# A change to a kernel

A Trainium2 kernel in Tile for eight cores. Each change is traced through the code before it is run; then its result is given, and at the end why.

## The inputs

From the reference program:

~~~python
kernel_name = 'mk_cond_resid_d2_seqx_r2_08221c'
~~~

The reference program's inputs, by name, type and shape, before any split over the cores:

~~~text
x: bfloat16 [4, 1024, 1024]
cond_2048: bfloat16 [4, 1024]
L0_cond_W_emb: bfloat16 [1024, 2048]
L0_cond_b_emb: bfloat16 [2048]
L0_cond_g_norm: bfloat16 [1024]
L0_cond_W_qkv: bfloat16 [1024, 3072]
L0_cond_g_q: bfloat16 [64]
L0_cond_g_k: bfloat16 [64]
L0_cond_W_out: bfloat16 [1024, 1024]
L1_cond_b: bfloat16 [1024]
~~~

## The kernel

This version passes the check below.

~~~python
import concourse.bass as bass
import concourse.tile as tile
from concourse import mybir
from concourse.libnrt import PhysicalAddress, get_dma_mask_from_physical, logical_to_physical_core_id
from concourse.masks import make_identity
BF = mybir.dt.bfloat16
F32 = mybir.dt.float32
A = mybir.AluOpType
AF = mybir.ActivationFunctionType
POOL = mybir.EngineType.Pool
SP = mybir.EngineType.SP
ALL = ("core_a", "core_b", "hbm")
PAIR = ("core_a", "core_b")
def input_shard_spec():
    return {
        "x": (PAIR, None, None),
        "L0_cond_W_emb": (None, ALL),
        "L0_cond_W_out": (None, "hbm"),
        "L1_cond_b": ("hbm",),
    }
def _target(arm, r):
    base = arm.logical - arm.logical % 8
    phys = logical_to_physical_core_id(base + r, arm.node_id_4)
    pa = PhysicalAddress.from_phys(phys, node_id=arm.node_id_4)
    return pa, get_dma_mask_from_physical(arm.pa.phys, phys)
def kernel(tc, ins, outs):
    nc = tc.nc
    x, cond = ins["x"], ins["cond_2048"]
    We, be = ins["L0_cond_W_emb"], ins["L0_cond_b_emb"]
    gn, Wqkv = ins["L0_cond_g_norm"], ins["L0_cond_W_qkv"]
    gq, gk = ins["L0_cond_g_q"], ins["L0_cond_g_k"]
    Wo, b1 = ins["L0_cond_W_out"], ins["L1_cond_b"]
    out = outs[0]
    pieces = [(0, 4), (512, 2), (768, 1), (896, 1)]
    gath = [nc.dram_tensor(f"gath{i}", [8, 128, n, 512], BF, kind="Internal") for i, (_, n) in enumerate(pieces)]
    qb = [(0, 512), (512, 256), (768, 256)]
    trips = [(0, 0, 4), (1, 0, 4), (2, 0, 3), (2, 3, 4)]
    pid = nc.partition_id()
    half = pid & 1
    ENG = mybir.EngineType
    with (
        tc.sbuf_pool(name="sb", bufs=1) as sb,
        tc.sbuf_pool(name="wk", bufs=2) as wk,
        tc.sbuf_pool(name="pt", bufs=3) as pt,
        tc.psum_pool(name="psS", bufs=2) as psS,
        tc.psum_pool(name="psA", bufs=4) as psA,
        tc.manual_schedule(engines={ENG.PE, ENG.Activation, ENG.DVE, ENG.Pool, ENG.SP}),
    ):
        ident = sb.tile([128, 128], BF, name="ident")
        rows = [sb.tile([128, 128], BF, name=f"rows{i}") for i in range(2)]
        We_s = sb.tile([128, 8, 256], BF, name="We_s")
        xt = [sb.tile([128, 1024], BF, name=f"xt{i}") for i in range(8)]
        W_s = [[sb.tile([128, 8, 256], BF, name=f"W{i}{j}") for j in range(2)] for i in range(2)]
        Wv = sb.tile([128, 8, 512], BF, name="Wv")
        Wo_s = [sb.tile([128, 4, 512], BF, name=f"Wo{i}") for i in range(2)]
        b1_s = sb.tile([128, 512], BF, name="b1_s")
        oT = [sb.tile([128, 4, n], BF, name=f"oT{i}") for i, (_, n) in enumerate(qb)]
        peer = [sb.tile([128, p1 - p0, qb[b][1]], BF, name=f"peer{i}") for i, (b, p0, p1) in enumerate(trips)]
        ssr = sb.tile([128, 8, 2], F32, name="ssr")
        ost = [sb.tile([128, n, 512], BF, name=f"ost{i}") for i, (_, n) in enumerate(pieces)]
        for t in rows:
            nc.vector.memset(t[:], 0.0)
        nc.scalar.dma_start(out=rows[0][0:32, :], in_=cond[:, :].rearrange("b (k c) -> (b k) c", c=128))
        nc.sync.dma_start(out=We_s[:], in_=We[:, :].rearrange("(k p) c -> p k c", p=128))
        nc.scalar.dma_start(out=rows[1][0:16, :], in_=be[:].rearrange("(r c) -> r c", c=128))
        nc.scalar.dma_start(out=rows[1][16:24, :], in_=gn[:].rearrange("(r c) -> r c", c=128))
        for w, g in enumerate((gq, gk)):
            nc.scalar.dma_start(
                out=rows[1][24 + w : 25 + w, :].rearrange("a (d c) -> a d c", d=2),
                in_=g[:].rearrange("(a d c) -> a d c", a=1, d=1).broadcast_to([1, 2, 64]),
            )
        nc.scalar.preload_act_table_set("natural_log_exp_and_others")
        xr = x[0, :, :].rearrange("(n p) d -> p n d", p=128)
        Wr = Wqkv[:, :].rearrange("(k p) c -> p k c", p=128)
        for i in range(4):
            nc.sync.dma_start(out=xt[i][:], in_=xr[:, i, :])
        for w in (1, 0):
            nc.sync.dma_start(out=W_s[w][0][:], in_=Wr[:, :, bass.ds(half * 512 + 1024 * w, 256)])
        for i in range(4, 8):
            nc.sync.dma_start(out=xt[i][:], in_=xr[:, i, :])
        nc.sync.dma_start(out=Wv[:], in_=Wr[:, :, bass.ds(half * 512 + 2048, 512)])
        for w in range(2):
            nc.sync.dma_start(out=W_s[w][1][:], in_=Wr[:, :, bass.ds(half * 512 + 1024 * w + 256, 256)])
        nc.sync.dma_start(
            out=Wo_s[0][:], in_=Wo[bass.ds(half * 512, 512), :].rearrange("(k p) c -> p k c", p=128)
        )
        nc.sync.dma_start(
            out=Wo_s[1][:], in_=Wo[bass.ds(512 - half * 512, 512), :].rearrange("(k p) c -> p k c", p=128)
        )
        nc.sync.dma_start(out=b1_s[:], in_=b1[:].rearrange("(a c) -> a c", a=1).broadcast_to([128, 512]))
        make_identity(nc, ident[:])
        e6 = sb.tile([128, 1], F32, name="e6")
        nc.vector.memset(e6[:], 1e-6)
        with tc.collective(
            replica_groups=[list(range(8))],
            shared_outs=[ssr[:], *[t[:] for t in peer], *[t[:, :, :, :] for t in gath]],
            sems=9,
        ) as cc:
            cps = psA.tile([128, 128], BF, name="cps", tag="acc")
            nc.tensor.transpose(cps[:], rows[0][:], ident[:])
            condT = sb.tile([128, 8, 4], BF, name="condT")
            nc.vector.tensor_copy(condT[:], cps[:, 0:32].rearrange("p (b k) -> p k b", b=4))
            eps = psA.tile([128, 2, 4], F32, name="eps", tag="acc")
            for c in range(2):
                for k in range(8):
                    nc.tensor.matmul(
                        eps[:, c, :],
                        We_s[:, k, 128 * c : 128 * c + 128],
                        condT[:, k, :],
                        start=(k == 0),
                        stop=(k == 7),
                    )
            ssm = sb.tile([128, 2, 4, 2], F32, name="ssm")
            nc.vector.tensor_copy(ssm[:], eps[:].unsqueeze(3).broadcast_to([128, 2, 4, 2]))
            inc = cc.remote_dma_broadcast_einops(
                ssr[:],
                ssm[:].rearrange("p c b d -> p c (b d)"),
                remote_sem=cc.sems[0],
                rearrange="R p c S -> S p R c",
            )
            cc.wait_inc(cc.sems[0], inc, acquire=[ssr[:]])
            ssx = sb.tile([128, 8], F32, name="ssx")
            rx = sb.tile([128, 8], F32, name="rx")
            xnT = sb.tile([128, 8, 1024], BF, name="xnT")
            dg = {}
            def x_stats(i):
                scr = wk.tile([128, 1024], BF, name="scr", tag=f"scr{i % 2}", bufs=1)
                if i % 2 == 0:
                    nc.scalar.activation(scr[:], xt[i][:], AF.Square, accum_out=ssx[:, i : i + 1])
                else:
                    nc.vector.scalar_tensor_tensor(
                        scr[:], xt[i][:], 1.0, xt[i][:], A.mult, A.mult, accum_out=ssx[:, i : i + 1]
                    )
            def x_rms(i):
                sl = slice(i, i + 1)
                nc.scalar.activation(rx[:, sl], ssx[:, sl], AF.Ln, scale=1.0 / 1024, bias=e6[:])
                nc.scalar.activation(rx[:, sl], rx[:, sl], AF.Exp, scale=-0.5)
                dg[i] = wk.tile([128, 128], BF, name=f"dg{i}", tag="dg", bufs=8)
                nc.vector.tensor_scalar(dg[i][:], ident[:], rx[:, sl], None, A.mult)
            def x_tr(ps, i, db):
                c = 128 * (i % 4)
                nc.tensor.matmul(
                    ps[:, c : c + 128], xt[i][:, 128 * db : 128 * db + 128], dg[i][:], start=True, stop=True
                )
            def x_mod(ps, th, db):
                dst = xnT[:, db, 512 * th : 512 * th + 512]
                if db % 2 == 0:
                    nc.vector.tensor_scalar(
                        dst, ps, s1[:, db : db + 1], ssb[:, 8 + db : 9 + db], A.mult, A.add
                    )
                else:
                    nc.scalar.activation(
                        dst, ps, AF.Identity, scale=s1[:, db : db + 1], bias=ssb[:, 8 + db : 9 + db]
                    )
            def x_banks(n):
                big = [psS.tile([128, 2, 512], F32, name="psxx", tag="S") for _ in range(2)]
                return [big[i // 2][:, i % 2, :] for i in range(4)] + [
                    psA.tile([128, 512], F32, name="psx", tag="acc")[:] for _ in range(n)
                ]
            for i in range(4):
                x_stats(i)
                if i:
                    x_rms(i - 1)
            x_rms(3)
            vps = psA.tile([128, 128], BF, name="vps", tag="acc")
            nc.tensor.transpose(vps[:], rows[1][:], ident[:])
            vec = sb.tile([128, 26], F32, name="vec")
            nc.vector.tensor_copy(vec[:], vps[:, 0:26])
            ssb = sb.tile([128, 16], F32, name="ssb")
            nc.vector.tensor_tensor(ssb[:], ssr[:].rearrange("p r c -> p (r c)"), vec[:, 0:16], A.add)
            s1 = sb.tile([128, 8], F32, name="s1")
            nc.vector.scalar_tensor_tensor(s1[:], ssb[:, 0:8], 1.0, vec[:, 16:24], A.add, A.mult)
            psx = x_banks(4)
            for i in range(4):
                for db in range(8):
                    x_tr(psx[db], i, db)
            for db in range(8):
                x_mod(psx[db], 0, db)
            msk = sb.tile([128, 4], BF, name="msk")
            gg = sb.tile([128, 1], F32, name="gg")
            g8 = sb.tile([128, 1], F32, name="g8")
            nc.gpsimd.tensor_tensor(gg[:], vec[:, 24:25], vec[:, 25:26], A.mult)
            nc.gpsimd.tensor_scalar(g8[:], gg[:], 0.125, None, A.mult)
            nc.gpsimd.tensor_tensor(gg[:], gg[:], gg[:], A.mult)
            nc.gpsimd.memset(msk[:], 0.0)
            for hh in range(2):
                sl = slice(64 * hh, 64 * hh + 64)
                nc.gpsimd.memset(msk[sl, hh : hh + 1], 1.0)
                nc.gpsimd.tensor_copy(msk[sl, 2 + hh : 3 + hh], gg[sl, :])
            V = sb.tile([128, 8, 8, 65], BF, name="V")
            nc.gpsimd.memset(V[:, :, :, 64:65], 1.0)
            xpT = sb.tile([128, 4, 1027], BF, name="xpT")
            nc.gpsimd.memset(xpT[:, :, 0:3], 0.0)
            dgc = sb.tile([128, 4, 4, 128], BF, name="dgc")
            wc = sb.tile([128, 4, 4], F32, name="wc")
            def late_consts(m):
                if m == 0:
                    nc.gpsimd.tensor_copy(wc[:], condT[:, bass.ds((nc.gpsimd.partition_id() & 1) * 4, 4), :])
                    nc.gpsimd.tensor_scalar(wc[:, :, 3:4], wc[:, :, 3:4], 1.0, None, A.add)
                for j in range(4):
                    nc.gpsimd.tensor_scalar(dgc[:, m, j, :], ident[:], wc[:, m, j : j + 1], None, A.mult)
                blk = Wo_s[0][:, m, 128 * m : 128 * m + 128]
                nc.gpsimd.tensor_tensor(blk, blk, ident[:], A.add)
            qT = [sb.tile([128, 1024], BF, name=f"qT{p}") for p in range(4)]
            kT = [sb.tile([128, 1024], BF, name=f"kT{p}") for p in range(4)]
            rk = sb.tile([128, 4, 8, 2], F32, name="rk")
            rq = sb.tile([128, 2, 4, 4, 2], BF, name="rq")
            G = sb.tile([128, 2, 4, 4, 2], F32, name="G")
            raw, sq, rb = {}, {}, {}
            def U(p, w, th, late=False):
                ps = psA.tile([128, 512], F32, name="psq", tag="acc")
                for k in range(8):
                    nc.tensor.matmul(
                        ps[:],
                        W_s[w][p // 2][:, k, 128 * (p % 2) : 128 * (p % 2) + 128],
                        xnT[:, k, 512 * th : 512 * th + 512],
                        start=(k == 0),
                        stop=(k == 7),
                    )
                def evac():
                    sq[p, w, th] = wk.tile([128, 512], BF, name="sq", tag="sq", bufs=4)
                    if w:
                        dst = kT[p][:, 512 * th : 512 * th + 512]
                    else:
                        raw[p, th] = wk.tile([128, 512], BF, name="raw", tag="raw", bufs=3)
                        dst = raw[p, th][:]
                    nc.scalar.activation(sq[p, w, th][:], ps[:], AF.Square)
                    nc.vector.tensor_copy(dst, ps[:])
                if late:
                    return evac
                evac()
            def NK(p, th):
                ssq = psA.tile([128, 4, 2], F32, name="ssk", tag="acc")
                for i in range(4):
                    nc.tensor.matmul(
                        ssq[:, i, :], sq[p, 1, th][:, 128 * i : 128 * i + 128], msk[:, 0:2], start=True, stop=True
                    )
                ln = wk.tile([128, 4, 2], F32, name="lnk", tag="ln")
                nc.scalar.activation(ln[:], ssq[:], AF.Ln, scale=1.0 / 64, bias=e6[:])
                nc.scalar.activation(rk[:, p, 4 * th : 4 * th + 4, :], ln[:], AF.Exp, scale=-0.5)
            def N1(p, th):
                ssq = psA.tile([128, 4, 4], F32, name="ssq", tag="acc")
                for i in range(4):
                    nc.tensor.matmul(
                        ssq[:, i, :], sq[p, 0, th][:, 128 * i : 128 * i + 128], msk[:], start=True, stop=True
                    )
                ln = wk.tile([128, 4, 2], F32, name="ln", tag="ln")
                nc.scalar.activation(ln[:], ssq[:, :, 0:2], AF.Ln, scale=1.0 / 64, bias=e6[:])
                nc.scalar.activation(rq[:, th, p, :, :], ln[:], AF.Exp, scale=-0.5)
                nc.vector.tensor_copy(G[:, th, p, :, :], ssq[:, :, 2:4])
                rb[p, th] = wk.tile([128, 4, 2, 64], BF, name="rb", tag="rb")
                nc.gpsimd.tensor_copy(
                    rb[p, th][:], rq[:, th, p, :, :].unsqueeze(3).broadcast_to([128, 4, 2, 64])
                )
            def N2(p, th):
                R = psA.tile([128, 512], F32, name="R", tag="acc")
                for i in range(4):
                    nc.tensor.matmul(
                        R[:, 128 * i : 128 * i + 128], rb[p, th][:, i, :, :], ident[:], start=True, stop=True
                    )
                nc.vector.scalar_tensor_tensor(
                    qT[p][:, 512 * th : 512 * th + 512], raw[p, th][:], g8[:], R[:], A.mult, A.mult
                )
            def VU(t):
                ps = psA.tile([128, 512], F32, name="psv", tag="acc")
                for k in range(8):
                    nc.tensor.matmul(
                        ps[:],
                        xnT[:, k, 128 * t : 128 * t + 128],
                        Wv[:, k, :],
                        start=(k == 0),
                        stop=(k == 7),
                    )
                nc.vector.tensor_copy(V[:, t, :, 0:64], ps[:].rearrange("p (h d) -> p h d", h=8))
            PT = {}
            def S(p, b):
                if b == 0:
                    PT[p] = pt.tile([128, 8, 2, 512], BF, name="PT", tag="PT")
                for kt in (2 * b, 2 * b + 1):
                    ps = psS.tile([128, 2, 512], F32, name="S", tag="S")
                    for hh in range(2):
                        sl = slice(64 * hh, 64 * hh + 64)
                        nc.tensor.matmul(
                            ps[:, hh, :], kT[p][sl, 128 * kt : 128 * kt + 128], qT[p][sl, 0:512], start=True, stop=True
                        )
                    for hh in range(2):
                        nc.scalar.activation(
                            PT[p][:, kt, hh, :], ps[:, hh, :], AF.Exp, scale=rk[:, p, kt, hh : hh + 1]
                        )
            def SQ(p, qq, b):
                if (p, qq) not in PT:
                    t = pt.tile([128, 2, 8, 2, 256], BF, name="PTq", tag="PT")
                    PT[p, qq], PT[p + 1, qq] = t[:, 0], t[:, 1]
                for kk in (4 * b, 4 * b + 2):
                    ps = psS.tile([128, 2, 2, 256], F32, name="S", tag="S")
                    for j in range(2):
                        for hh in range(2):
                            sl = slice(64 * hh, 64 * hh + 64)
                            nc.tensor.matmul(
                                ps[:, hh, j, :],
                                kT[p][sl, 128 * (kk + j) : 128 * (kk + j) + 128],
                                qT[p][sl, 512 + 256 * qq : 768 + 256 * qq],
                                start=True,
                                stop=True,
                            )
                    for j in range(2):
                        for hh in range(2):
                            nc.scalar.activation(
                                PT[p, qq][:, kk + j, hh, :],
                                ps[:, hh, j, :],
                                AF.Exp,
                                scale=rk[:, p, kk + j, hh : hh + 1],
                            )
            o_t = {}
            def PV(key, hh):
                p, n = (key, 4) if isinstance(key, int) else (key[0], 2)
                if hh == 0:
                    o_t[key] = wk.tile([128, 4, 128], BF, name="o", tag="o", bufs=3)
                o = o_t[key]
                ps = psA.tile([128, 4, 65], F32, name="pso", tag="acc")
                for a in range(n):
                    for kt in range(8):
                        nc.tensor.matmul(
                            ps[:, a, :],
                            PT[key][:, kt, hh, 128 * a : 128 * a + 128],
                            V[:, kt, 2 * p + hh, :],
                            start=(kt == 0),
                            stop=(kt == 7),
                        )
                rc = wk.tile([128, 4, 1], F32, name="rc", tag="rc")
                nc.vector.reciprocal(rc[:, 0:n, :], ps[:, 0:n, 64:65])
                nc.vector.tensor_tensor(
                    o[:, 0:n, 64 * hh : 64 * hh + 64],
                    ps[:, 0:n, 0:64],
                    rc[:, 0:n, :].broadcast_to([128, n, 64]),
                    A.mult,
                )
            def OT(key):
                p, n, b = (key, 4, 0) if isinstance(key, int) else (key[0], 2, 1 + key[1])
                tp = psA.tile([128, 512], BF, name="tp", tag="acc")
                for a in range(n):
                    nc.tensor.transpose(tp[:, 128 * a : 128 * a + 128], o_t[key][:, a, :], ident[:])
                nc.vector.tensor_copy(oT[b][:, p, :], tp[:, 0 : 128 * n])
            def send_o(i):
                b, p0, p1 = trips[i]
                for arm in tc.SwitchCoreId([POOL], n=128):
                    pa, mask = _target(arm, (arm.logical % 8) ^ 1)
                    cc.remote_dma(
                        peer[i][:],
                        oT[b][:, p0:p1, :],
                        remote_sem=cc.sems[1 + i],
                        pid=pa.pnc,
                        routing_id=pa.rid,
                        dma_engine_mask=mask,
                    )
                    cc.wait_inc(cc.sems[1 + i], bin(mask).count("1"), acquire=[peer[i][:]])
            ops = {}
            pe_half = nc.tensor.partition_id() & 1
            def OPa(b, m):
                t0, n = qb[b]
                ps = ops[b, m] = psA.tile([128, 512], F32, name="psu", tag="acc")
                ms = slice(128 * m, 128 * m + 128)
                for p in range(4):
                    nc.tensor.matmul(ps[:, 0:n], Wo_s[0][:, p, ms], oT[b][:, p, :], start=(p == 0), stop=False)
                for i in range(n // 128):
                    nc.tensor.matmul(
                        ps[:, 128 * i : 128 * i + 128],
                        xt[t0 // 128 + i][:, bass.ds(pe_half * 512 + 128 * m, 128)],
                        ident[:],
                        start=False,
                        stop=False,
                    )
            def OPb(i, m):
                b, p0, p1 = trips[i]
                t0, n = qb[b]
                ps = ops[b, m]
                ms = slice(128 * m, 128 * m + 128)
                for p in range(p0, p1):
                    nc.tensor.matmul(ps[:, 0:n], Wo_s[1][:, p, ms], peer[i][:, p - p0, :], start=False, stop=(p == 3))
                if p1 == 4:
                    nc.vector.tensor_copy(xpT[:, m, 3 + t0 : 3 + t0 + n], ps[:, 0:n])
            def OP(b, m):
                OPa(b, m)
                OPb(b, m)
            def CV(t):
                for pc, (r0, n) in enumerate(pieces):
                    if r0 <= 128 * t < r0 + 128 * n:
                        break
                i = t - r0 // 128
                ps = psA.tile([128, 512], F32, name="psc", tag="acc")
                t0 = 128 * t
                for m in range(4):
                    for j in range(4):
                        nc.tensor.matmul(
                            ps[:, 128 * m : 128 * m + 128],
                            xpT[:, m, t0 + j : t0 + j + 128],
                            dgc[:, m, j, :],
                            start=(j == 0),
                            stop=(j == 3),
                        )
                nc.vector.tensor_tensor(ost[pc][:, i, :], ps[:], b1_s[:], A.add)
            def send_out(pc):
                r0, n = pieces[pc]
                orows = out[:, r0 : r0 + 128 * n, :].rearrange("b (i p) (h c) -> b h p i c", p=128, h=2)
                sem = cc.sems[5 + pc]
                for arm in tc.SwitchCoreId([POOL, SP], n=128):
                    r = arm.logical % 8
                    if r:
                        pa, mask = _target(arm, 0)
                        cc.remote_dma(
                            gath[pc][r, :, :, :],
                            ost[pc][:],
                            remote_sem=sem,
                            pid=pa.pnc,
                            routing_id=pa.rid,
                            dma_engine_mask=mask,
                        )
                    else:
                        tot = sum(
                            bin(get_dma_mask_from_physical(_target(arm, k)[0].phys, arm.pa.phys)).count("1")
                            for k in range(1, 8)
                        )
                        nc.sync.dma_start(out=orows[0, 0], in_=ost[pc][:])
                        cc.wait_inc(sem, tot, acquire=[gath[pc][:, :, :, :]])
                        nc.sync.dma_start(out=orows[0, 1], in_=gath[pc][1, :, :, :])
                        for bb in range(1, 4):
                            if n == 1:
                                nc.sync.dma_start(
                                    out=out[bb, r0 : r0 + 128, :].rearrange("p (h c) -> p h c", h=2),
                                    in_=gath[pc][2 * bb : 2 * bb + 2, :, 0, :].rearrange("h p c -> p h c"),
                                )
                            else:
                                for h in range(2):
                                    nc.sync.dma_start(out=orows[bb, h], in_=gath[pc][2 * bb + h, :, :, :])
            e1 = U(0, 1, 0, True)
            e2 = U(0, 0, 0, True)
            e3 = U(1, 1, 0, True)
            x_stats(4)
            x_stats(5)
            e1()
            x_stats(6)
            x_stats(7)
            e2()
            for i in range(4, 8):
                x_rms(i)
            e3()
            psx = x_banks(0)
            for db in range(4):
                for i in range(4, 8):
                    x_tr(psx[db], i, db)
                x_mod(psx[db], 1, db)
            NK(0, 0)
            N1(0, 0)
            for db in range(4, 8):
                ps = psA.tile([128, 512], F32, name="psx", tag="acc")
                for i in range(4, 8):
                    x_tr(ps, i, db)
                x_mod(ps[:], 1, db)
            N2(0, 0)
            U(1, 0, 0)
            S(0, 0); U(0, 1, 1)
            S(0, 1); VU(0); NK(0, 1); NK(1, 0)
            S(0, 2); VU(1); N1(1, 0)
            S(0, 3); VU(2); N2(1, 0); VU(3); U(1, 1, 1)
            S(1, 0); VU(4); NK(1, 1); U(2, 0, 0)
            late_consts(0)
            S(1, 1); VU(5); U(2, 1, 0); N1(2, 0)
            late_consts(1)
            S(1, 2); VU(6); U(2, 1, 1); N2(2, 0); NK(2, 0)
            S(1, 3); VU(7); NK(2, 1)
            S(2, 0); U(3, 0, 0); PV(0, 0)
            late_consts(2)
            S(2, 1); U(3, 1, 0); N1(3, 0); PV(0, 1)
            late_consts(3)
            S(2, 2); U(3, 1, 1); N2(3, 0); NK(3, 0); OT(0)
            S(2, 3); PV(1, 0); NK(3, 1)
            S(3, 0); PV(1, 1); U(0, 0, 1)
            S(3, 1); PV(2, 0); OT(1); U(1, 0, 1); N1(0, 1)
            S(3, 2); PV(2, 1); N1(1, 1); N2(0, 1)
            S(3, 3); OT(2); N2(1, 1)
            SQ(0, 0, 0); PV(3, 0)
            SQ(0, 0, 1); PV(3, 1); U(2, 0, 1); OT(3)
            send_o(0)
            SQ(1, 0, 0); U(3, 0, 1); N1(2, 1)
            SQ(1, 0, 1); PV((0, 0), 0); PV((0, 0), 1); N2(2, 1); N1(3, 1)
            SQ(2, 0, 0); OP(0, 0); OT((0, 0)); N2(3, 1)
            SQ(2, 0, 1); PV((1, 0), 0); PV((1, 0), 1); OP(0, 1)
            SQ(3, 0, 0); OT((1, 0)); OP(0, 2)
            SQ(3, 0, 1); PV((2, 0), 0); PV((2, 0), 1); OP(0, 3)
            SQ(0, 1, 0); OT((2, 0)); CV(0); CV(1)
            SQ(0, 1, 1); PV((3, 0), 0); PV((3, 0), 1); CV(2); OT((3, 0))
            send_o(1)
            SQ(1, 1, 0); CV(3)
            send_out(0)
            SQ(1, 1, 1); PV((0, 1), 0); PV((0, 1), 1); OP(1, 0)
            SQ(2, 1, 0); OT((0, 1)); OP(1, 1)
            SQ(2, 1, 1); PV((1, 1), 0); PV((1, 1), 1); OP(1, 2)
            SQ(3, 1, 0); OT((1, 1)); OP(1, 3); CV(4)
            SQ(3, 1, 1); PV((2, 1), 0); PV((2, 1), 1); CV(5); OT((2, 1))
            send_out(1)
            send_o(2)
            PV((3, 1), 0); PV((3, 1), 1)
            OT((3, 1))
            send_o(3)
            for m in range(4):
                OPa(2, m)
            for m in range(4):
                OPb(2, m)
            for m in range(4):
                OPb(3, m)
            CV(6)
            send_out(2)
            CV(7)
            send_out(3)
~~~

## The check

Each version is built for the chip and then run in the instruction-level simulator with its race detector on. The run must end, and the outputs must be finite and agree with the reference within bounds. A version can fail by a data race, a semaphore race, a deadlock, NaN or inf, wrong values, a read of memory that it has not written, or a refusal by the build. The simulator fills memory that was never written with NaN and refuses most reads of bytes that still belong to an earlier tile. Tile gives a tile its slot at its first write; tiles of one tag take their slots in the order in which the code first writes them, while other ready work may be reordered; a deadlock over slots is found when the kernel is built.

## Change 1, to the kernel above

~~~diff
--- before.py
+++ after.py
@@ -31,17 +31,17 @@
     gq, gk = ins["L0_cond_g_q"], ins["L0_cond_g_k"]
     Wo, b1 = ins["L0_cond_W_out"], ins["L1_cond_b"]
     out = outs[0]
-    pieces = [(0, 4), (512, 2), (768, 1), (896, 1)]
+    pieces = [(0, 2), (256, 2), (512, 2), (768, 1), (896, 1)]
     gath = [nc.dram_tensor(f"gath{i}", [8, 128, n, 512], BF, kind="Internal") for i, (_, n) in enumerate(pieces)]
-    qb = [(0, 512), (512, 256), (768, 256)]
-    trips = [(0, 0, 4), (1, 0, 4), (2, 0, 3), (2, 3, 4)]
+    qb = [(256 * i, 256) for i in range(4)]
+    trips = [(0, 0, 4), (1, 0, 4), (2, 0, 4), (3, 0, 3), (3, 3, 4)]
     pid = nc.partition_id()
     half = pid & 1
     ENG = mybir.EngineType
     with (
         tc.sbuf_pool(name="sb", bufs=1) as sb,
         tc.sbuf_pool(name="wk", bufs=2) as wk,
-        tc.sbuf_pool(name="pt", bufs=3) as pt,
+        tc.sbuf_pool(name="pt", bufs=6) as pt,
         tc.psum_pool(name="psS", bufs=2) as psS,
         tc.psum_pool(name="psA", bufs=4) as psA,
         tc.manual_schedule(engines={ENG.PE, ENG.Activation, ENG.DVE, ENG.Pool, ENG.SP}),
@@ -94,7 +94,7 @@
         with tc.collective(
             replica_groups=[list(range(8))],
             shared_outs=[ssr[:], *[t[:] for t in peer], *[t[:, :, :, :] for t in gath]],
-            sems=9,
+            sems=11,
         ) as cc:
             cps = psA.tile([128, 128], BF, name="cps", tag="acc")
             nc.tensor.transpose(cps[:], rows[0][:], ident[:])
@@ -273,24 +273,9 @@
                     )
                 nc.vector.tensor_copy(V[:, t, :, 0:64], ps[:].rearrange("p (h d) -> p h d", h=8))
             PT = {}
-            def S(p, b):
+            def SQ(p, qq, b):
                 if b == 0:
-                    PT[p] = pt.tile([128, 8, 2, 512], BF, name="PT", tag="PT")
-                for kt in (2 * b, 2 * b + 1):
-                    ps = psS.tile([128, 2, 512], F32, name="S", tag="S")
-                    for hh in range(2):
-                        sl = slice(64 * hh, 64 * hh + 64)
-                        nc.tensor.matmul(
-                            ps[:, hh, :], kT[p][sl, 128 * kt : 128 * kt + 128], qT[p][sl, 0:512], start=True, stop=True
-                        )
-                    for hh in range(2):
-                        nc.scalar.activation(
-                            PT[p][:, kt, hh, :], ps[:, hh, :], AF.Exp, scale=rk[:, p, kt, hh : hh + 1]
-                        )
-            def SQ(p, qq, b):
-                if (p, qq) not in PT:
-                    t = pt.tile([128, 2, 8, 2, 256], BF, name="PTq", tag="PT")
-                    PT[p, qq], PT[p + 1, qq] = t[:, 0], t[:, 1]
+                    PT[p, qq] = pt.tile([128, 8, 2, 256], BF, name="PT", tag="PT")
                 for kk in (4 * b, 4 * b + 2):
                     ps = psS.tile([128, 2, 2, 256], F32, name="S", tag="S")
                     for j in range(2):
@@ -299,7 +284,7 @@
                             nc.tensor.matmul(
                                 ps[:, hh, j, :],
                                 kT[p][sl, 128 * (kk + j) : 128 * (kk + j) + 128],
-                                qT[p][sl, 512 + 256 * qq : 768 + 256 * qq],
+                                qT[p][sl, 256 * qq : 256 * qq + 256],
                                 start=True,
                                 stop=True,
                             )
@@ -312,12 +297,12 @@
                                 scale=rk[:, p, kk + j, hh : hh + 1],
                             )
             o_t = {}
-            def PV(key, hh):
-                p, n = (key, 4) if isinstance(key, int) else (key[0], 2)
+            def PV(p, qq, hh):
+                key, n = (p, qq), 2
                 if hh == 0:
-                    o_t[key] = wk.tile([128, 4, 128], BF, name="o", tag="o", bufs=3)
+                    o_t[key] = wk.tile([128, 2, 128], BF, name="o", tag="o", bufs=4)
                 o = o_t[key]
-                ps = psA.tile([128, 4, 65], F32, name="pso", tag="acc")
+                ps = psA.tile([128, 2, 65], F32, name="pso", tag="acc")
                 for a in range(n):
                     for kt in range(8):
                         nc.tensor.matmul(
@@ -327,20 +312,20 @@
                             start=(kt == 0),
                             stop=(kt == 7),
                         )
-                rc = wk.tile([128, 4, 1], F32, name="rc", tag="rc")
-                nc.vector.reciprocal(rc[:, 0:n, :], ps[:, 0:n, 64:65])
+                rc = wk.tile([128, 2, 1], F32, name="rc", tag="rc")
+                nc.vector.reciprocal(rc[:], ps[:, :, 64:65])
                 nc.vector.tensor_tensor(
-                    o[:, 0:n, 64 * hh : 64 * hh + 64],
-                    ps[:, 0:n, 0:64],
-                    rc[:, 0:n, :].broadcast_to([128, n, 64]),
+                    o[:, :, 64 * hh : 64 * hh + 64],
+                    ps[:, :, 0:64],
+                    rc[:].broadcast_to([128, 2, 64]),
                     A.mult,
                 )
-            def OT(key):
-                p, n, b = (key, 4, 0) if isinstance(key, int) else (key[0], 2, 1 + key[1])
-                tp = psA.tile([128, 512], BF, name="tp", tag="acc")
+            def OT(p, qq):
+                n = 2
+                tp = psA.tile([128, 256], BF, name="tp", tag="acc")
                 for a in range(n):
-                    nc.tensor.transpose(tp[:, 128 * a : 128 * a + 128], o_t[key][:, a, :], ident[:])
-                nc.vector.tensor_copy(oT[b][:, p, :], tp[:, 0 : 128 * n])
+                    nc.tensor.transpose(tp[:, 128 * a : 128 * a + 128], o_t[p, qq][:, a, :], ident[:])
+                nc.vector.tensor_copy(oT[qq][:, p, :], tp[:])
             def send_o(i):
                 b, p0, p1 = trips[i]
                 for arm in tc.SwitchCoreId([POOL], n=128):
@@ -402,7 +387,7 @@
             def send_out(pc):
                 r0, n = pieces[pc]
                 orows = out[:, r0 : r0 + 128 * n, :].rearrange("b (i p) (h c) -> b h p i c", p=128, h=2)
-                sem = cc.sems[5 + pc]
+                sem = cc.sems[6 + pc]
                 for arm in tc.SwitchCoreId([POOL, SP], n=128):
                     r = arm.logical % 8
                     if r:
@@ -458,57 +443,65 @@
                 x_mod(ps[:], 1, db)
             N2(0, 0)
             U(1, 0, 0)
-            S(0, 0); U(0, 1, 1)
-            S(0, 1); VU(0); NK(0, 1); NK(1, 0)
-            S(0, 2); VU(1); N1(1, 0)
-            S(0, 3); VU(2); N2(1, 0); VU(3); U(1, 1, 1)
-            S(1, 0); VU(4); NK(1, 1); U(2, 0, 0)
+            SQ(0, 0, 0); U(0, 1, 1); VU(0); NK(0, 1); NK(1, 0); N1(1, 0)
+            SQ(0, 0, 1); U(1, 1, 1); VU(1); N2(1, 0)
+            SQ(1, 0, 0); U(2, 1, 0); VU(2); NK(1, 1)
+            SQ(1, 0, 1); U(2, 0, 0); VU(3); NK(2, 0); N1(2, 0); U(2, 1, 1); N2(2, 0)
             late_consts(0)
-            S(1, 1); VU(5); U(2, 1, 0); N1(2, 0)
+            SQ(2, 0, 0); U(3, 1, 0); VU(4); NK(2, 1)
+            SQ(2, 0, 1); U(3, 0, 0); VU(5); NK(3, 0); N1(3, 0); U(3, 1, 1); N2(3, 0)
             late_consts(1)
-            S(1, 2); VU(6); U(2, 1, 1); N2(2, 0); NK(2, 0)
-            S(1, 3); VU(7); NK(2, 1)
-            S(2, 0); U(3, 0, 0); PV(0, 0)
+            SQ(3, 0, 0); VU(6); NK(3, 1)
+            SQ(3, 0, 1); VU(7)
             late_consts(2)
-            S(2, 1); U(3, 1, 0); N1(3, 0); PV(0, 1)
             late_consts(3)
-            S(2, 2); U(3, 1, 1); N2(3, 0); NK(3, 0); OT(0)
-            S(2, 3); PV(1, 0); NK(3, 1)
-            S(3, 0); PV(1, 1); U(0, 0, 1)
-            S(3, 1); PV(2, 0); OT(1); U(1, 0, 1); N1(0, 1)
-            S(3, 2); PV(2, 1); N1(1, 1); N2(0, 1)
-            S(3, 3); OT(2); N2(1, 1)
-            SQ(0, 0, 0); PV(3, 0)
-            SQ(0, 0, 1); PV(3, 1); U(2, 0, 1); OT(3)
+            def PVs(p, qq):
+                PV(p, qq, 0)
+                PV(p, qq, 1)
+            SQ(0, 1, 0); PVs(0, 0)
+            SQ(0, 1, 1); PVs(1, 0); OT(0, 0)
+            SQ(1, 1, 0); PVs(2, 0); OT(1, 0)
+            SQ(1, 1, 1); PVs(3, 0); OT(2, 0); OT(3, 0)
             send_o(0)
-            SQ(1, 0, 0); U(3, 0, 1); N1(2, 1)
-            SQ(1, 0, 1); PV((0, 0), 0); PV((0, 0), 1); N2(2, 1); N1(3, 1)
-            SQ(2, 0, 0); OP(0, 0); OT((0, 0)); N2(3, 1)
-            SQ(2, 0, 1); PV((1, 0), 0); PV((1, 0), 1); OP(0, 1)
-            SQ(3, 0, 0); OT((1, 0)); OP(0, 2)
-            SQ(3, 0, 1); PV((2, 0), 0); PV((2, 0), 1); OP(0, 3)
-            SQ(0, 1, 0); OT((2, 0)); CV(0); CV(1)
-            SQ(0, 1, 1); PV((3, 0), 0); PV((3, 0), 1); CV(2); OT((3, 0))
+            SQ(2, 1, 0); U(0, 0, 1)
+            SQ(2, 1, 1); U(1, 0, 1); N1(0, 1)
+            SQ(3, 1, 0); PVs(0, 1); OP(0, 0); N2(0, 1); N1(1, 1); OT(0, 1)
+            SQ(3, 1, 1); PVs(1, 1); OP(0, 1); OT(1, 1); N2(1, 1)
+            SQ(0, 2, 0); OP(0, 2); OP(0, 3); PVs(2, 1)
+            SQ(0, 2, 1); PVs(3, 1); CV(0); OT(2, 1); OT(3, 1)
             send_o(1)
-            SQ(1, 1, 0); CV(3)
+            SQ(1, 2, 0); CV(1)
             send_out(0)
-            SQ(1, 1, 1); PV((0, 1), 0); PV((0, 1), 1); OP(1, 0)
-            SQ(2, 1, 0); OT((0, 1)); OP(1, 1)
-            SQ(2, 1, 1); PV((1, 1), 0); PV((1, 1), 1); OP(1, 2)
-            SQ(3, 1, 0); OT((1, 1)); OP(1, 3); CV(4)
-            SQ(3, 1, 1); PV((2, 1), 0); PV((2, 1), 1); CV(5); OT((2, 1))
+            SQ(1, 2, 1); U(2, 0, 1)
+            U(3, 0, 1); N1(2, 1); PVs(0, 2); OT(0, 2); N2(2, 1); N1(3, 1)
+            SQ(2, 2, 0); OP(1, 0); OP(1, 1); N2(3, 1)
+            SQ(2, 2, 1); PVs(1, 2); OP(1, 2); OT(1, 2)
+            SQ(3, 2, 0); OP(1, 3); CV(2)
+            SQ(3, 2, 1); PVs(2, 2); CV(3); OT(2, 2)
             send_out(1)
+            SQ(0, 3, 0); PVs(3, 2); OT(3, 2)
             send_o(2)
-            PV((3, 1), 0); PV((3, 1), 1)
-            OT((3, 1))
+            SQ(0, 3, 1)
+            SQ(1, 3, 0); PVs(0, 3); OP(2, 0); OT(0, 3)
+            SQ(1, 3, 1); OP(2, 1); OP(2, 2)
+            SQ(2, 3, 0); PVs(1, 3); OP(2, 3); OT(1, 3)
+            SQ(2, 3, 1); CV(4); CV(5)
+            send_out(2)
+            SQ(3, 3, 0); PVs(2, 3); OT(2, 3)
             send_o(3)
-            for m in range(4):
-                OPa(2, m)
-            for m in range(4):
-                OPb(2, m)
+            SQ(3, 3, 1)
+            for m in range(2):
+                OPa(3, m)
+            PVs(3, 3)
+            OT(3, 3)
+            send_o(4)
+            for m in range(2, 4):
+                OPa(3, m)
             for m in range(4):
                 OPb(3, m)
+            for m in range(4):
+                OPb(4, m)
             CV(6)
-            send_out(2)
+            send_out(3)
             CV(7)
-            send_out(3)
+            send_out(4)
~~~

### Trace

1. The diff, in order.
 - `pieces` becomes five entries; this touches `gath`, `ost`, `send_out` and `sems[6 + pc]`.
 - `qb` becomes four blocks of 256; this touches `oT`, `peer` and `OPa`/`OPb`.
 - `trips` becomes five, with block 3 split as (3,0,3) and (3,3,4).
 - Pool `pt` goes from 3 to 6 bufs, and `sems` from 9 to 11.
 - `S` is removed. `SQ` makes one `PT` tile of [128,8,2,256] per (p, qq) and reads `qT` columns 256*qq onward.
 - `PV` and `OT` take (p, qq). Tag `o` goes to 4 bufs, with `pso` and `tp` smaller.
 - The whole schedule after `U(1, 0, 0)` is rewritten, including the tail where `OPa(3, m)` is split in two.

2. Semaphores. `send_o(i)` uses `cc.sems[1 + i]` with i from 0 to 4, giving 1..5. `send_out(pc)` uses `6 + pc` with pc from 0 to 4, giving 6..10. Index 0 belongs to the broadcast. That is eleven distinct semaphores against `sems=11`, each used for one trip, so none is shared.

3. Space. Old `PT` took 8*2*512*2 = 16384 bytes times 3; new takes 8*2*256*2 = 8192 times 6, so 49152 both ways. Tag `o` goes from 3*1024 to 4*512, and `rc` shrinks. `oT`, `peer` and `ost` keep their totals (4*1024 columns, 4*1024 columns, 8 blocks of 512). PSUM: `psS` has 2 slots of 2 banks and `psA` 4 of one bank, 8 in all. No growth.

4. Are K-side operands ready for each `SQ`? b=0 covers kt 0..3 and b=1 covers kt 4..7.
 - `SQ(0,0,0)` needs `NK(0,0)` and `N2(0,0)`, both earlier.
 - `SQ(0,0,1)` needs `U(0,1,1)` and `NK(0,1)`, on the line before.
 - `SQ(1,0,0)` needs `NK(1,0)` and `N2(1,0)`; `SQ(1,0,1)` needs `U(1,1,1)` and `NK(1,1)`. All stand on earlier lines.
 - `SQ(2,0,0)` follows `NK(2,0); N1(2,0); U(2,1,1); N2(2,0)`, and `SQ(2,0,1)` follows `NK(2,1)`.
 - `SQ(3,0,0)` follows `N2(3,0)`, and `SQ(3,0,1)` follows `NK(3,1)`.
 
 All written first.

5. Q side of the second half. qq=2 reads `qT` columns 512..767, written by `N2(p,1)`. `N2(0,1)` stands on the `SQ(3,1,0)` line, before `SQ(0,2,0)`. `N2(1,1)` precedes `SQ(1,2,0)`. `N2(2,1)` precedes `SQ(2,2,0)`. `N2(3,1)` stands on the `SQ(2,2,0)` line, before `SQ(3,2,0)`. Closed by those lines.

6. Can a slot request wait on a later read?
 - `sq`, 4 bufs: the fifth write (0,1,1) reuses (0,1,0), read by `NK(0,0)`. The ninth (2,1,1) reuses (1,0,0), read by `N1(1,0)`. The twelfth (3,1,1) reuses (2,0,0), read by `N1(2,0)`. The last, (3,0,1), reuses (3,1,1), read by `NK(3,1)`. All reads are earlier.
 - `raw`, 3 bufs: (3,0) reuses (0,0), after `N2(0,0)`; (3,1) reuses (0,1), after `N2(0,1)`.
 - `rb`, 2 bufs: `N1(2,1)` needs `N2(0,1)` and `N1(3,1)` needs `N2(1,1)`, both earlier.
 - `PT`, 6 bufs: the seventh, (2,1), needs `PVs(0,0)`; (0,3) needs `PVs(2,1)`; (3,3) needs `PVs(1,2)`. All earlier.
 - `o`, 4 bufs: (0,1) needs `OT(0,0)`; (0,2) needs `OT(0,1)`; (3,3) needs `OT(3,2)`. All earlier.
 
 No cycle here.

7. `V` readiness: `VU(7)` stands on the `SQ(3,0,1)` line, before the first `PVs(0,0)`. `late_consts` 0..3 precede `OP(0,0)` and `CV(0)`.

8. Projection of blocks 0 to 2. `OP(b, m)` calls `OPb(b, m)`, and trips 0, 1 and 2 carry b = 0, 1, 2 with p 0..3, so the index agrees. `OP(0,0)` follows `OT(3, 0)` and `send_o(0)`. `OP(1,0)` follows `OT(3, 1)` and `send_o(1)`. `OP(2,0)` follows `OT(3, 2)` and `send_o(2)`. All four head pairs of `oT[b]` are written.

9. Convolution reads. `CV(0)` and `CV(1)` read `xpT` columns 0..258; `OP(0, m)` writes 3..258 and the memset writes 0..2. `CV(2)` and `CV(3)` reach column 514 after `OP(1,3)`. `CV(4)` and `CV(5)` reach column 770 after `OP(2,3)`. The piece lookup maps t=2 to pc 1 and t=4 to pc 2, matching the `send_out` order.

10. Exchange order. Core 0 waits in `send_out(1)` for the others, whose `send_out(1)` stands before their own `send_o(2)` and needs only trips 0 and 1. The same holds for `send_out(2)` before `send_o(3)`. No cross-core cycle appears.

11. The tail. The order is `send_o(3)`, `SQ(3, 3, 1)`, `for m in range(2): OPa(3, m)`, `PVs(3, 3)`, `OT(3, 3)`, `send_o(4)`, then `OPa(3, m)` for m = 2, 3. Are all operands of the early `OPa` written? Its body is `for p in range(4): nc.tensor.matmul(ps[:, 0:n], Wo_s[0][:, p, ms], oT[b][:, p, :], ...)`. With b=3 it reads `oT[3][:, 0..3, :]`. The writer is `nc.vector.tensor_copy(oT[qq][:, p, :], tp[:])` in `OT(p, 3)`: p=0, 1, 2 come from `OT(0,3)`, `OT(1,3)` and `OT(2,3)`, all earlier. p=3 comes only from `OT(3, 3)`, which stands after these two calls.

12. Can anything move the write ahead? Dependencies follow traced order, so the later write of `oT[3][:, 3, :]` is ordered after the earlier read, as a write after a read. `manual_schedule` names PE and DVE. `OT(3,3)` also depends on `PVs(3,3)`, traced after the read. Does an older value lie in those bytes? `oT3` is its own tile in pool `sb` with bufs=1, no line memsets it, and no earlier line writes its p=3 part. So the m=0 and m=1 matmuls with p=3 read 256 columns that were never written, filled with NaN. The products would enter the `psu` accumulators, then `xpT`, then `CV(6)` and `CV(7)` on every core.

13. Remaining tail. `psA`: two slots are held by `OPa(3,0)` and `OPa(3,1)`, leaving two for `pso` and `tp`; then four are held until the `OPb(4, m)` copies, after which `psc` gets one. `OPb(3)` uses `peer[3]` with p 0..2 and `OPb(4)` uses `peer[4]` with p=3, stopping there. These close.

14. Weighing. Slots, semaphores, space and exchanges hold. One fault is certain on every schedule: `OPa(3, 0)` and `OPa(3, 1)` read `oT[3][:, 3, :]` before `OT(3, 3)` writes it. The first event is the read of unwritten SBUF; NaN in the outputs would be its consequence. The forecast is a failure by a read of memory never written, with NaN as the other face of the same fault.

Verdict before the run: it reads memory that it has not written, or goes out of bounds (chance of passing: 3 in 100).

### Result

The version read memory that it had not written, or went out of bounds.

~~~text
concourse.bass_interp.WorkerFailure: Worker process crashed during simulation: 3 (exit code 1), 4 (exit code 1), 5 (exit code 1), 6 (exit code 1), 7 (exit code 1), 8 (exit code 1)
Worker 3 raised RuntimeError: Attempt to read data for sbuf tensor oT3_141 (id: 29) accessed memory that's uninitialized
(The other workers' errors are in this exception's `raised`, and on stderr.)
~~~

## Trying a fix

Steps 11 and 12 found this fault. The message's `oT3_141` is `oT[3]`, unwritten at p=3 when the early `OPa(3, m)` loop reads it; worker 3 names it. A repair has to put `OT(3, 3)` before all four `OPa(3, m)` calls; moving two calls suffices.

~~~diff
--- before.py
+++ after.py
@@ -491,10 +491,8 @@
             send_o(3)
             SQ(3, 3, 1)
-            for m in range(2):
-                OPa(3, m)
             PVs(3, 3)
             OT(3, 3)
             send_o(4)
-            for m in range(2, 4):
+            for m in range(4):
                 OPa(3, m)
             for m in range(4):
~~~

With the patch, `OT(0, 3)` to `OT(3, 3)` all precede the first `OPa(3, m)`, so every part of `oT[3]` is written before it is read. The four `psu` tiles then take the four `psA` slots after `pso` and `tp` are done, and the `OPb(4, m)` copies release them for `psc`. Space and semaphore counts stay the same. The remaining risk is a second fault that the crash hid in the rewritten schedule or exchanges; the slot orders recounted show none. Chance of passing: 90 in 100.

The patched version passed the check.

The run confirms that the crash is gone and no second fault shows in the simulator; nothing was run on a chip. The patch cures the fault but adds more order than needed: `OPa(3, 0)` and `OPa(3, 1)` no longer stand ahead of `PVs(3, 3)`, a part of the change given up. "has to put `OT(3, 3)` before all four" is false: only their p = 3 products need it; p = 0 to 2 and the `xt` products do not.

## Why change 1 failed

Here the check refuses the matmul's read of memory that was never written, and a write traced later can only follow the read. Before the change, `OT((3, 1))` preceded every `OPa(2, m)`. A chip would be harmed too (not run): TensorE would multiply whatever the bytes held and sum it into `psu`, so the last 256 columns of `xpT` for m = 0 and 1 would be wrong.

The trace in hindsight. The forecast was right. Step 11 decided it, and step 12 excluded an older value and any reordering; both hold. Recounted and found to hold: the eleven semaphores of step 2, the 49152 bytes of `PT` in step 3, and that the slot reuses of step 6 close no cycle. The message shows the refused read; the spread of NaN, which step 12 follows as far as `CV(7)` and step 14 to the outputs, was not run. What waits in step 10 is core 0's later DMA that reads `gath[1]`: `cc.wait_inc` itself holds no engine. The patched version leaves the exchange order of step 10 as it was. Its four last `psu` tiles are first written after the last `pso` and `tp`, unlike in step 13, so its pass tests the exchange order but not the slot holding that step 13 counts for the early pair.

To carry over. When an accumulation is moved ahead of a late producer, list every slice its loop reads and check that each one's writer is already traced; splitting the loop by slice keeps the early part legal.
